# A change to a kernel

A Trainium2 kernel in raw Bass. Each change is traced through the code before it is run; then its result is given, and at the end why.

## The inputs

From the reference program:

~~~python
kernel_name = 'mk_seq_postln_d2_jaxref_r8_37ae21'
~~~

The reference program's inputs, by name, type and shape:

~~~text
L0_attn_x: float32 [4, 1024, 128]
L0_attn_t: float32 [512, 128]
L0_ffn_w_shared_in: float32 [128, 256]
L0_ffn_w_shared_out: float32 [128, 128]
L0_ffn_w1_shared: float32 [128, 256]
L0_ffn_w2: float32 [8, 128, 128]
L0_ffn_w_gate: float32 [128, 8]
L0_ffn_gate_bias: float32 [8]
L1_attn_phazor: float32 [128, 2]
L1_attn_phazor_init: float32 [128, 2]
L1_attn_last_conv_re: float32 [128]
L1_attn_last_conv_im: float32 [128]
L1_ffn_w_shared_in: float32 [128, 256]
L1_ffn_w_shared_out: float32 [128, 128]
L1_ffn_w1_shared: float32 [128, 256]
L1_ffn_w2: float32 [8, 128, 128]
L1_ffn_w_gate: float32 [128, 8]
L1_ffn_gate_bias: float32 [8]
~~~

## The kernel

This version passes the check below. Parts that the changes do not touch are left out, as marked.

~~~python
import numpy as np
import concourse.bass as bass
from concourse import mybir
from contextlib import ExitStack
F32 = mybir.dt.float32
BF16 = mybir.dt.bfloat16
ALU = mybir.AluOpType
ACT = mybir.ActivationFunctionType
AX = mybir.AxisListType
ADD, SUB, MUL = ALU.add, ALU.subtract, ALU.mult
P = 128
BATCH, TIME = 4, 1024
TAPS = 512
CHUNKS = TIME // P
WIDE = BATCH * P
HALF = WIDE // 2
GROUP = 512
TILES = GROUP // P
EXPERTS = 8
# ... lines 20 to 24 left out
HEADS = EXPERTS // 2
UNITS = 2 + 4 * TILES
SCALAR_PAIRS = (0, 1, 2, 3)
# ... lines 28 to 30 left out
def vector_pair(pair):
    return 2 + 2 * HEADS * sum(1 if p in SCALAR_PAIRS else 2 for p in range(pair))
def vector_ops(pair, half, tile):
    return vector_pair(pair) + 2 * HEADS * (half + 1) - 2 + tile + 1
def scalar_ops(pair, tile):
    return 2 * HEADS * SCALAR_PAIRS.index(pair) + HEADS * (tile + 1)
VECTOR_OPS = vector_pair(TILES)
SCALAR_OPS = 2 * HEADS * len(SCALAR_PAIRS)
# ... lines 39 to 67 left out
def constants():
# ... lines 69 to 71 left out
    return {
# ... lines 73 to 76 left out
        "rank": np.tile(np.arange(EXPERTS, 0, -1, dtype=np.float32), (P, 2 * TILES, 1)),
    }
def build(nc, d, out):
    ctx = ExitStack()
    with ctx:
        def sb(name, shape, dt=F32):
            return ctx.enter_context(nc.sbuf_tensor(name, shape, dt))
        def sem(name):
            return ctx.enter_context(nc.semaphore(name))
        xy = sb("xy", [P, CHUNKS, WIDE])
        y_all = xy[:].rearrange("p n (b c) -> p n b c", b=BATCH)
# ... lines 88 to 106 left out
        rank = sb("rank", [P, 2 * TILES, EXPERTS])
# ... lines 108 to 113 left out
        tok1 = sb("tok1", [P, 2, TILES, P])
        x1T = sb("x1T", [P, 2, GROUP])
        tok2 = sb("tok2", [P, 2, TILES, P])
        tok4 = late[0].rearrange("p (g t c) -> p g t c", g=2, t=TILES)
        x2T = sb("x2T", [P, 2, GROUP])
        y = [sb(f"y{l}", [P, 2, TILES, P]) for l in range(2)]
        part = sb("part", [P, 2, HEADS, 2, P])
# ... lines 121 to 125 left out
        NT = 2 * TILES
# ... lines 127 to 130 left out
        NB = [[sb(f"bn{i}_{g}", [P, TILES, 6]) for g in range(2)] for i in range(2)]
        SM = [[sb(f"sm{i}_{g}", [P, TILES, 2]) for g in range(2)] for i in range(2)]
        VE, NM, RS, SH, DM, QM, VR = ([[sb(f"{n}{i}_{g}", [P, TILES]) for g in range(2)] for i in range(2)]
                                      for n in ("ve", "nm", "rs", "shift", "dm", "qm", "vr"))
        stats1, sums1 = sb("stats1", [P, BATCH * NT, 6]), sb("sums1", [P, BATCH * NT, 2])
        nm1, dm1, qm1, vr1, ve1, rs1, sh1 = (sb(n, [P, BATCH, NT])
# ... lines 137 to 140 left out
        phazor, phazor_init, last = sb("phazor", [P, 2]), sb("phazor_init", [P, 2]), sb("last", [P, 2])
# ... lines 142 to 148 left out
        t_ps = [ps[6], ps[7]]
        to_tok, to_ch, route_ps = ps[0], ps[1], ps[0]
        o_ps = [ps[2], ps[3], ps[4], ps[5]]
        def hidden_ps(unit, odd):
            if unit % 2 == 0:
                return ps[6], ps[7]
            first = (2 * odd + 2 * (unit == 1)) % 4
            return o_ps[first], o_ps[first + 1]
        x_loaded = [[sem(f"x_loaded{h}_{n}") for n in range(CHUNKS)] for h in range(2)]
        t_loaded, param_loaded = sem("t_loaded"), sem("param_loaded")
        fwd_loaded = [sem(f"fwd_loaded{i}") for i in range(3)]
        inv_loaded, const_loaded = sem("inv_loaded"), sem("const_loaded")
        weights_loaded = [sem(f"weights_loaded{l}") for l in range(2)]
        set_up = sem("set_up")
        dve_t, fwd_step = sem("dve_t"), [sem(f"fwd_step{h}") for h in range(2)]
        fwd_scaled = sem("fwd_scaled")
        t_block, x_block, t_kept = sem("t_block"), sem("x_block"), sem("t_kept")
        dve_t0 = sem("dve_t0")
        products, spectra, z_block, z_kept = sem("products"), sem("spectra"), sem("z_block"), sem("z_kept")
        dve_inv, pool_inv = sem("dve_inv"), sem("pool_inv")
        pool_col, pool_tab, dve_tab = sem("pool_col"), sem("pool_tab"), sem("dve_tab")
# ... lines 170 to 175 stand in the diff
        gate_done, up_done, silu_done, h_done = (sem(n) for n in ("gate_done", "up_done", "silu_done", "h_done"))
        o_ready, combined, weighed, part_added, y_done = (
            sem(n) for n in ("o_ready", "combined", "weighed", "part_added", "y_done"))
        driven, scanned, turned, added = sem("driven"), sem("scanned"), sem("turned"), sem("added")
        summed = sem("summed")
        tok4_free = [sem(f"tok4_free{g}") for g in range(2)]
        x_dram = d["L0_attn_x"].rearrange("b (n p) c -> p n b c", p=P)
        out_dram = out.rearrange("b (g n p) c -> p b g n c", p=P, g=2)
        T_DVE = ["delta", "re3", "V3", "A", "re1", "re5", "C", "V1", "V5", "Em", "Ep", "Fm", "Fp", "re2", "re4",
                 "k0", "k6"]
        FWD = ["d06", "E", "d24", "D", "s15", "d15", "A", "B", "H", "F", "re1", "re5", "C", "G", "V1", "V5",
               "re3", "V3", "Em", "Ep", "Fm", "Fp", "V2", "V4", "re2", "re4", "k0", "k6"]
        INV_DVE = ["a", "rm", "cc", "sm", "t2", "r", "g", "v", "u", "gv", "m", "s", "um", "o", "q", "t1", "y3",
                   "f", "w", "y2", "y4", "qr", "qm", "y1", "y5", "y7"]
        INV_POOL = ["aR", "p", "e", "ep", "y0", "y6"]
        U_READY = {1: "V1", 5: "V5", 3: "V3", 2: "re2", 4: "re4", 0: "k6"}
        def after(steps, name):
            return steps.index(name) + 1
        GATE_STEPS = 19
        LN_STEPS, LN1_STEPS = TILES + 5, NT + 5
        def s_next(i):
# ... lines 197 to 199 left out
        def ch_use(i):
            if isinstance(i, int) and i == 0:
                return {1: (2, 3), 2: (4, 5), 3: (6, 7)}
            if isinstance(i, int) and i == BATCH - 1:
# ... lines 204 to 206 left out
        def norm_number(norm, b, g):
            return {2: (0, b * 4 + g), 3: (0, b * 4 + 2 + g), 4: (1, b * 2 + g + AHEAD)}[norm]
        def early(n):
            return isinstance(n, int) and n < 2
        def double_tables(engine, queue, done, steps, j):
            n, tmp = 1 << j, table_tmp
            r, i_ = powers[:, j, 0:1], powers[:, j, 1:2]
            def tick(ins):
                steps.append(0)
                ins.then_inc(done, 1)
            if steps:
                queue.wait_ge(done, len(steps))
# ... lines 219 to 222 left out
            queue.wait_ge(done, len(steps))
            tick(engine.tensor_tensor(cosT[:, n:2 * n], cosT[:, n:2 * n], tmp[:, 0:n], SUB))
            tick(engine.tensor_tensor(sinT[:, n:2 * n], sinT[:, n:2 * n], tmp[:, 512:512 + n], ADD))
        def forward_transform(engine, queue, half, part):
            tt, scaled = engine.tensor_tensor, []
            def stt(out, a, factor, b, op0, op1):
                if half == 0:
                    return engine.scalar_tensor_tensor(out, a, factor, b, op0, op1)
                k = {0: 0, 1: 1, 2: 4, 3: 6}[part] + len(scaled)
# ... lines 232 to 242 left out
            if part == 0:
# ... lines 244 to 254 left out
            if part == 1:
# ... lines 256 to 266 left out
            if part == 2:
# ... lines 268 to 275 left out
            if part == 3:
# ... lines 277 to 289 left out
        def _(sp):
            sp.dma_start(t_in, d["L0_attn_t"].rearrange("(n p) c -> p n c", p=P)).then_inc(t_loaded, 16)
            for half in range(2):
                b = 2 * half
                for n in (0, 6, 2, 4, 1, 5, 3, 7):
                    sp.dma_start(y_all[:, n, b:b + 2], x_dram[:, n, b:b + 2]).then_inc(x_loaded[half][n], 16)
                if half == 0:
                    sp.dma_start(fwd[:, 2:4], d["fwd"][:, 2:4]).then_inc(fwd_loaded[1], 16)
                    sp.dma_start(fwd[:, 0:5:4], d["fwd"][:, 0:5:4]).then_inc(fwd_loaded[2], 16)
                    sp.dma_start(inv[:], d["inv"]).then_inc(inv_loaded, 16)
                l, w = half, f"L{half}_ffn_"
                sp.dma_start(w_sin[l][:], d[w + "w_shared_in"]).then_inc(weights_loaded[l], 16)
                sp.dma_start(w_rin[l][:], d[w + "w1_shared"]).then_inc(weights_loaded[l], 16)
                sp.dma_start(w_sout[l][:], d[w + "w_shared_out"]).then_inc(weights_loaded[l], 16)
                sp.dma_start(w_exp[l][:], d[w + "w2"].rearrange("e h c -> h e c")).then_inc(weights_loaded[l], 16)
                sp.dma_start(w_gate[l][:], d[w + "w_gate"]).then_inc(weights_loaded[l], 16)
                sp.dma_start(bias[l][:], d[w + "gate_bias"].partition_broadcast(P)).then_inc(weights_loaded[l], 16)
            for g in range(2):
                sp.sem_inc(tok4_free[g], 16)
            sp.sem_inc(dve_ln[1], AHEAD * LN_STEPS)
            sp.sem_inc(pool_ln[1], AHEAD * 3)
            sp.sem_inc(normed[1], AHEAD)
# ... lines 312 to 317 stand in the diff
            store(BATCH - 1)
            for g in range(2):
                sp.wait_ge(tok4_free[g], 16 * (BATCH + 1))
        @block.tensor
        def _(pe):
            mm = nc.tensor.matmul
            def filter_block(i):
                k = ORDER[i]
                if i >= 2:
                    pe.wait_ge(t_kept, i - 1)
                for o in range(2):
                    for q in range(2):
                        last = mm(t_ps[i % 2][:, o * P:(o + 1) * P], fwd[:, k, 2 * o + q, :], t_u[:, k, q, :],
                                  start=(q == 0), stop=(q == 1))
                last.then_inc(t_block, 1)
            def forward_block(half, i):
                k = ORDER[i]
                pe.wait_ge(fwd_step[half], after(FWD, U_READY[k]))
                if half == 1 and i == 0:
                    pe.wait_ge(combined, VECTOR_OPS)
                    pe.wait_ge(weighed, SCALAR_OPS)
                if i >= 3:
                    pe.wait_ge(products, 24 * half + 4 * (i - 2))
                for o in range(2):
                    for q in range(2):
                        last = mm(x_ps[i % 3][o], fwd[:, k, 2 * o + q, :], u[k][q], start=(q == 0), stop=(q == 1))
                last.then_inc(x_block, 1)
            def inverse_block(half, i):
# ... lines 346 to 353 left out
                for o in range(2):
                    for q in range(2):
                        last = mm(x_ps[i % 3][o], inv[:, k, 2 * o + q, :], spec[k][q], start=(q == 0), stop=(q == 1))
                last.then_inc(z_block, 1)
            def channels(norm, b, g):
                if norm == 1:
                    use = g if isinstance(b, int) and b == 0 else ch_use(b - 1)[1][g]
                else:
                    use = ch_use(b)[norm][g]
                if norm == 1:
                    pe.wait_ge(normed1, b * 2 + g + 1)
                else:
                    stage, n = norm_number(norm, b, g)
                    pe.wait_ge(normed[stage], n + 1)
                if not (isinstance(use, int) and use == 0):
                    pe.wait_ge(ch_copied, use)
                for t in range(TILES):
                    last = nc.tensor.transpose(to_ch[:, t * P:(t + 1) * P], (tok1, tok2, tok3)[norm - 1][:, g, t, :],
                                               ident[:])
                last.then_inc(ch_ready, 1)
            def to_tokens(zT, g, ready, count, read, value):
                pe.wait_ge(ready, count)
                pe.wait_ge(read, value)
                for t in range(TILES):
                    last = nc.tensor.transpose(to_tok[:, t * P:(t + 1) * P], zT[:, g, t * P:(t + 1) * P], ident[:])
                last.then_inc(tok_ready, 1)
            def logits(s, l, xT, use, read=None, value=None):
# ... lines 381 to 383 left out
                for t in range(2 * TILES):
                    last = mm(route_ps[:, t * EXPERTS:(t + 1) * EXPERTS],
                              xT[:, t // TILES, (t % TILES) * P:(t % TILES + 1) * P], w_gate[l][:],
                              start=True, stop=True)
                last.then_inc(logits_done, 1)
            def unit_read(n, u):
                pair, half, tile = (u - 2) // 4, (u - 2) // 2 % 2, u % 2
                if u < 2:
                    pe.wait_ge(combined, n * VECTOR_OPS + u + 1)
                elif half == 1 and pair in SCALAR_PAIRS:
                    pe.wait_ge(weighed, n * SCALAR_OPS + scalar_ops(pair, tile))
                else:
                    pe.wait_ge(combined, n * VECTOR_OPS + vector_ops(pair, half, tile))
            def hidden(s, l, xT, unit, use, last=None, odd=False):
# ... lines 398 to 401 left out
                if unit == 2 or unit == 0 and not (isinstance(s, int) and s == 0):
                    pe.wait_ge(h_done, s * 4 + unit - 1)
                elif kind == 1 and isinstance(last, str) and last == "spectra":
# ... lines 405 to 407 left out
                elif kind == 1 and isinstance(last, str):
                    pe.wait_ge(h_done, s * 4 + unit - 3)
                elif kind == 1 and last is not None:
                    unit_read(last, UNITS - 5 + unit)
                    unit_read(last, UNITS - 4 + unit)
                elif kind == 1:
                    pe.wait_ge(z_kept, 12 if isinstance(s, int) and s == 0 else 24)
                mm(gate_ps[:], w[:, 0:P], xT[:, g, :], start=True, stop=True).then_inc(gate_done, 1)
                mm(up_ps[:], w[:, P:2 * P], xT[:, g, :], start=True, stop=True).then_inc(up_done, 1)
            def experts(s, l, odd, hooks, after=None):
# ... lines 418 to 427 left out
                for g in range(2):
                    o = bank(unit)
                    for t in range(TILES):
                        last = mm(o[:, t * P:(t + 1) * P], h_shared[l][:, g, t * P:(t + 1) * P], w_sout[l][:],
                                  start=True, stop=True)
                    last.then_inc(o_ready, 1)
                    unit += 1
                for pair in range(TILES):
                    if pair in hooks:
                        hooks[pair]()
                    for half in range(2):
                        w = w_exp[l][:, half * HEADS:(half + 1) * HEADS, :].rearrange("p e c -> p (e c)")
                        for tile in range(2):
                            g, t = pair // 2, 2 * (pair % 2) + tile
# ... lines 442 to 444 left out
            def tokens3(i, g, s):
                if g == 0:
                    to_tokens(zT, 0, added, i * 2 + 1, dve_gate, s * GATE_STEPS + 1)
                else:
                    to_tokens(zT, 1, added, i * 2 + 2, normed[0], norm_number(3, i, 0)[1] + 1)
            def experts0(i):
                experts(s_next(i), 0, True, {0: lambda: channels(3, i, 0), 2: lambda: channels(3, i, 1)})
                logits(s_next(i) + 1, 1, x3T, ch_use(i)[3][1] + 1, normed[0], norm_number(3, i, 1)[1] + 1)
            def start():
# ... lines 454 to 458 left out
                for unit in range(4):
                    hidden(1, 0, x1T, unit, ch_use(0)[1][1] + 1, last="spectra")
# ... lines 461 to 468 left out
            def body(i, more=True):
                ch = ch_use(i)
                for unit in range(4):
                    hidden(s_mid(i), 1, x3T, unit, i * 6 + 2, last=s_mid(i) - 1, odd=True)
                    if unit == 1:
                        channels(2, i, 0)
                if more:
                    channels(1, i + 1, 0)
                    for unit in range(4):
                        hidden(s_next(i), 0, x1T, unit, ch[1][unit // 2] + 1, last="hidden", odd=True)
# ... lines 479 to 510 left out
            with pe.Fori(1, BATCH - 1) as i:
                body(i)
            body(BATCH - 1, more=False)
            final, use = 2 * BATCH - 1, ch_use(BATCH - 1)[3][0]
            for unit in range(4):
                if unit == 2:
                    channels(3, BATCH - 1, 1)
                    logits(final, 1, x3T, use + 2, normed[0], norm_number(3, BATCH - 1, 1)[1] + 1)
                hidden(final, 1, x3T, unit, use + 1 + unit // 2, last=final - 1)
            experts(final, 1, True, {}, after=final)
        @block.scalar
        def _(act):
            act.dma_start(phazor[:], d["L1_attn_phazor"]).then_inc(param_loaded, 16)
            act.dma_start(phazor_init[:], d["L1_attn_phazor_init"]).then_inc(param_loaded, 16)
            act.dma_start(last[:, 0:1], d["L1_attn_last_conv_re"].rearrange("(p o) -> p o", o=1)).then_inc(param_loaded, 16)
            act.dma_start(last[:, 1:2], d["L1_attn_last_conv_im"].rearrange("(p o) -> p o", o=1)).then_inc(param_loaded, 16)
            act.dma_start(fwd[:, 1:6:4], d["fwd"][:, 1:6:4]).then_inc(fwd_loaded[0], 16)
            act.dma_start(bin0[:], d["bin0"]).then_inc(const_loaded, 16)
            act.dma_start(ident[:], d["ident"]).then_inc(const_loaded, 16)
            act.dma_start(rank[:], d["rank"]).then_inc(const_loaded, 16)
            for i, k in enumerate(ORDER[:-1]):
                act.wait_ge(t_block, i + 1)
                nc.scalar.activation(t_spec[:, k], t_ps[i % 2][:, 0:2 * P].rearrange("p (a c) -> p a c", a=2),
                                     ACT.Copy).then_inc(t_kept, 1)
            def keep_inverse(half, i):
                act.wait_ge(z_block, 6 * half + i + 1)
                for o in range(2):
                    nc.scalar.activation(z[ORDER[i]][o], x_ps[i % 3][o], ACT.Copy).then_inc(z_kept, 1)
            def normalise1(b, g):
                act.wait_ge(pool_ln1, (b + 1) * 3)
                for t in range(TILES):
                    chunk = g * TILES + t
# ... lines 543 to 554 stand in the diff
                last.then_inc(normed[stage], 1)
            def copy_channels(xT, g, use):
                act.wait_ge(ch_ready, use + 1)
                nc.scalar.activation(xT[:, g, :], to_ch[:], ACT.Copy).then_inc(ch_copied, 1)
            def silu(s, unit, odd=False, first=False):
                act.wait_ge(gate_done, s * 4 + unit + 1)
                if not (first and unit < 2):
                    act.wait_ge(h_done, s * 4 + unit - 1)
                nc.scalar.activation(sil[:, unit % 2, :], hidden_ps(unit, odd)[0][:], ACT.Silu).then_inc(silu_done, 1)
            def exponentials(s):
                act.wait_ge(dve_gate, s * GATE_STEPS + 3)
                nc.scalar.activation(expo[:], logit[:], ACT.Exp).then_inc(exp_done, 1)
            def weigh(s, l, odd, pair, first=False):
                turn = SCALAR_PAIRS.index(pair)
                act.wait_ge(dve_gate, (s + 1) * GATE_STEPS)
                if not (first and turn < 2):
                    act.wait_ge(y_done, s * len(SCALAR_PAIRS) + turn - 1)
                for tile in range(2):
                    act.wait_ge(o_ready, s * UNITS + 2 + 4 * pair + 2 + tile + 1)
                    for e in range(HEADS, EXPERTS):
                        nc.scalar.activation(part[:, (turn + odd * len(SCALAR_PAIRS)) % 2, e - HEADS, tile, :],
                                             expert_out(odd, 1, tile, e), ACT.Copy,
                                             scale=gate_w[l][:, 2 * pair + tile, e:e + 1]).then_inc(weighed, 1)
            def experts0(i, mid=True):
# ... lines 579 to 581 left out
                if not mid:
                    normalise(3, i, 1)
                weigh(s, 0, True, 1)
                if mid:
                    normalise(4, i - 1, 0)
                weigh(s, 0, True, 2)
                copy_channels(x3T, 1, ch[3][1])
                if mid:
                    normalise(4, i - 1, 1)
                weigh(s, 0, True, 3)
                normalise(2, i + 1, 0)
            def start():
# ... lines 594 to 602 left out
                normalise(2, 0, 0)
                copy_channels(x2T, 0, ch[2][0])
                normalise(2, 0, 1)
# ... lines 606 to 611 left out
                normalise(3, 0, 0)
                experts0(0, mid=False)
            def body(i, more=True):
# ... lines 615 to 628 left out
                normalise(2, i, 1)
# ... lines 630 to 637 left out
                normalise(3, i, 0)
# ... lines 639 to 643 left out
                normalise(3, i, 1)
# ... lines 645 to 647 left out
                keep_inverse(0, n)
            normalise1(0, 0)
            normalise1(0, 1)
            copy_channels(x1T, 0, 0)
            copy_channels(x1T, 1, 1)
            exponentials(0)
            silu(0, 0, odd=True, first=True)
            silu(0, 1, odd=True, first=True)
            silu(0, 2, odd=True)
            silu(0, 3, odd=True)
            start()
            with act.Fori(1, BATCH - 1) as i:
                body(i)
            body(BATCH - 1, more=False)
            final, use = 2 * BATCH - 1, ch_use(BATCH - 1)[3][0]
            silu(final, 0)
            silu(final, 1)
            copy_channels(x3T, 1, use + 1)
            exponentials(final)
            silu(final, 2)
            silu(final, 3)
            for g in range(2):
# ... lines 670 to 677 stand in the diff
            nc.gpsimd.memset(half_neg[:], -0.5).then_inc(set_up, 1)
            nc.gpsimd.memset(eps[:], EPS).then_inc(set_up, 1)
            nc.gpsimd.memset(half_pos[:], 0.5).then_inc(set_up, 1)
            nc.gpsimd.memset(euler[:], float(np.e)).then_inc(set_up, 1)
            pool.wait_ge(param_loaded, 16 * 4)
            pool.wait_ge(set_up, 4)
            def step(ins, n):
                ins.then_inc(pool_col, 1)
                pool.wait_ge(pool_col, n)
            step(tt(col[:, 0:2], phazor[:], phazor[:], MUL), 1)
            step(tt(col[:, 2:3], col[:, 0:1], col[:, 1:2], ADD), 2)
            step(tt(col[:, 3:4], col[:, 2:3], half_pos[:, 0:1], ALU.pow), 3)
            step(tt(col[:, 4:5], col[:, 2:3], half_neg[:, 0:1], ALU.pow), 4)
            step(ts_(powers[:, 0, 0:2], phazor[:], col[:, 4:5], None, MUL), 5)
            step(ts_(col[:, 5:6], col[:, 3:4], -1.0, None, MUL), 6)
            step(tt(col[:, 6:7], euler[:, 0:1], col[:, 5:6], ALU.pow), 7)
            def tick(ins):
                tab.append(0)
                ins.then_inc(pool_tab, 1)
            tab = []
            zr, zi = powers[:, :, 0], powers[:, :, 1]
            tick(nc.gpsimd.memset(cosT[:, 0:1], 1.0))
            tick(nc.gpsimd.memset(sinT[:, 0:1], 0.0))
            for j in range(9):
# ... lines 702 to 705 left out
                tick(ts_(powers[:, j + 1, 1:2], r, i_, 2.0, MUL, MUL))
# ... lines 707 to 711 left out
            tick(tt(col[:, 8:9], last[:, 1:2], i_, MUL))
            tick(tt(col[:, 9:10], last[:, 1:2], r, MUL))
            tick(tt(col[:, 12:13], last[:, 0:1], r, MUL))
            tick(tt(col[:, 13:14], last[:, 0:1], i_, MUL))
# ... lines 716 to 724 left out
            def inverse_share(half):
# ... lines 726 to 728 left out
                done, kept = half * len(INV_POOL), 12 * half
# ... lines 730 to 736 left out
                pool.wait_ge(pool_inv, done + after(INV_POOL, "e"))
                tt(ep, e, p, ADD).then_inc(pool_inv, 1)
                pool.wait_ge(pool_inv, done + after(INV_POOL, "ep"))
# ... lines 740 to 748 left out
            def scale_shift(norm, b, g):
                stage, n = norm_number(norm, b, g)
                if not early(n):
                    pool.wait_ge(normed[stage], n - 1)
                pool.wait_ge(dve_ln[stage], (n + 1) * LN_STEPS)
                tt(VE[stage][g][:], VR[stage][g][:], eps[:, 0:TILES], ADD).then_inc(pool_ln[stage], 1)
                pool.wait_ge(pool_ln[stage], n * 3 + 1)
                tt(RS[stage][g][:], VE[stage][g][:], half_neg[:, 0:TILES], ALU.pow).then_inc(pool_ln[stage], 1)
                pool.wait_ge(pool_ln[stage], n * 3 + 2)
                tt(SH[stage][g][:], NM[stage][g][:], RS[stage][g][:], MUL).then_inc(pool_ln[stage], 1)
            def add_parts(s, l, odd, pair):
                turn = SCALAR_PAIRS.index(pair)
                p, done = part[:, (turn + odd * len(SCALAR_PAIRS)) % 2], (s * len(SCALAR_PAIRS) + turn) * 2
                pool.wait_ge(weighed, s * SCALAR_OPS + scalar_ops(pair, 1))
                tt(p[:, 0:2], p[:, 0:2], p[:, 2:4], ADD).then_inc(part_added, 1)
                pool.wait_ge(part_added, done + 1)
                tt(p[:, 0], p[:, 0], p[:, 1], ADD).then_inc(part_added, 1)
                pool.wait_ge(part_added, done + 2)
                pool.wait_ge(combined, s * VECTOR_OPS + vector_ops(pair, 0, 1))
                out_ = y[l][:, pair // 2, 2 * (pair % 2):2 * (pair % 2) + 2, :]
                tt(out_, out_, p[:, 0], ADD).then_inc(y_done, 1)
# ... lines 770 to 783 left out
            def experts0(i, mid=True):
                add_parts(s_next(i), 0, True, 0)
                if mid:
                    scale_shift(4, i - 1, 0)
                else:
                    scale_shift(3, i, 1)
                add_parts(s_next(i), 0, True, 1)
                if mid:
                    scale_shift(4, i - 1, 1)
# ... lines 793 to 795 left out
                scale_shift(2, i + 1, 0)
# ... lines 797 to 799 left out
            def start():
# ... lines 801 to 803 left out
                scale_shift(2, 0, 0)
                add_parts(0, 0, False, 3)
                for n in range(BLOCKS):
                    product_sums(1, n)
                    if n == 1:
                        scale_shift(2, 0, 1)
# ... lines 810 to 814 left out
                scale_shift(3, 0, 0)
                inverse_share(1)
                experts0(0, mid=False)
            def body(i, more=True):
                ch = ch_use(i)
                drive_state(i, 0, ch[2][0] + 1)
                scale_shift(2, i, 1)
# ... lines 822 to 825 left out
                turn_state(i, 1)
                scale_shift(3, i, 0)
                if more:
                    add_parts(s_mid(i), 1, False, 0)
                add_parts(s_mid(i), 1, False, 1)
                add_parts(s_mid(i), 1, False, 2)
                scale_shift(3, i, 1)
                add_parts(s_mid(i), 1, False, 3)
                if more:
                    experts0(i)
                else:
                    scale_shift(4, i - 1, 0)
                    scale_shift(4, i - 1, 1)
            for n in range(BLOCKS):
                product_sums(0, n)
            inverse_share(0)
            scale_shift1(0)
            scale_shift1(1)
            for quarter in range(4):
                forward_transform(nc.gpsimd, pool, 1, quarter)
            start()
            with pool.Fori(1, BATCH - 1) as i:
# ... lines 848 to 858 stand in the diff
            t = [t_in[:, n, :] for n in range(4)]
            A, C, Em, Ep = (t_w[:, i, :] for i in range(4))
            U = [[t_u[:, k, i, :] for i in range(2)] for k in range(BLOCKS)]
            dve.wait_ge(t_loaded, 16)
            ts_(t[0][0:1, :], t[0][0:1, :], 1.0, None, ADD).then_inc(dve_t, 1)
            dve.wait_ge(dve_t, after(T_DVE, "delta"))
            tt(U[3][0], t[0], t[2], SUB).then_inc(dve_t, 1)
            tt(U[3][1], t[1], t[3], SUB).then_inc(dve_t, 1)
            stt(A, t[2], 0.5, t[0], MUL, ADD).then_inc(dve_t, 1)
            dve.wait_ge(dve_t, after(T_DVE, "A"))
            stt(U[1][0], t[1], ROOT, A, MUL, ADD).then_inc(dve_t, 1)
            stt(U[5][0], t[1], -ROOT, A, MUL, ADD).then_inc(dve_t, 1)
            stt(C, t[1], 0.5, t[3], MUL, ADD).then_inc(dve_t, 1)
            dve.wait_ge(dve_t, after(T_DVE, "C"))
            stt(U[1][1], t[2], ROOT, C, MUL, ADD).then_inc(dve_t, 1)
            stt(U[5][1], t[2], -ROOT, C, MUL, ADD).then_inc(dve_t, 1)
            tt(Em, t[0], t[3], SUB).then_inc(dve_t, 1)
            tt(Ep, t[0], t[3], ADD).then_inc(dve_t, 1)
            tt(U[4][1], t[1], t[2], SUB).then_inc(dve_t, 1)
            tt(U[2][1], t[1], t[2], ADD).then_inc(dve_t, 1)
            dve.wait_ge(dve_t, after(T_DVE, "Fp"))
            stt(U[2][0], U[4][1], 0.5, Em, MUL, ADD).then_inc(dve_t, 1)
# ... lines 881 to 883 left out
            def keep_filter0():
# ... lines 885 to 889 left out
                ts_(t_spec[:, 0, 1, :], ti, bin0[:, 1:2], None, MUL).then_inc(dve_t0, 1)
                ts_(t_spec0[:, 1, :], ti, bin0[:, 0:1], None, MUL).then_inc(dve_t0, 1)
# ... lines 892 to 961 left out
            def moments1(b):
# ... lines 963 to 966 left out
                done = b * LN1_STEPS + NT
                dve.wait_ge(dve_ln1, done)
                tt(sums, even, odd, ADD).then_inc(dve_ln1, 1)
                tt(dm1[:, b], even[:, :, 0], odd[:, :, 0], SUB).then_inc(dve_ln1, 1)
                dve.wait_ge(dve_ln1, done + 1)
                ts_(nm1[:, b], sums[:, :, 0], -0.5, None, MUL).then_inc(dve_ln1, 1)
                dve.wait_ge(dve_ln1, done + 2)
                stt(qm1[:, b], dm1[:, b], 0.25, dm1[:, b], MUL, MUL).then_inc(dve_ln1, 1)
                dve.wait_ge(dve_ln1, done + 4)
                stt(vr1[:, b], sums[:, :, 1], 1.0 / P, qm1[:, b], MUL, ADD).then_inc(dve_ln1, 1)
            def moments(norm, b, g, s=None):
                stage, n = norm_number(norm, b, g)
                if norm == 3:
                    dve.wait_ge(tok_ready, b * 2 + g + 1)
                else:
                    dve.wait_ge(y_done, s * len(SCALAR_PAIRS) + sum(p // 2 <= g for p in SCALAR_PAIRS))
                    if g == 1:
                        dve.wait_ge(combined, (s + 1) * VECTOR_OPS)
                for t_ in range(TILES):
                    if norm == 3:
                        source = to_tok[:, t_ * P:(t_ + 1) * P]
                    else:
                        source = y[norm // 2 - 1][:, g, t_, :]
                    nc.vector.bn_stats(NB[stage][g][:, t_, :], source).then_inc(dve_ln[stage], 1)
                done = n * LN_STEPS
                even, odd = NB[stage][g][:, :, 1:3], NB[stage][g][:, :, 4:6]
                dve.wait_ge(dve_ln[stage], done + 4)
                tt(SM[stage][g][:], even, odd, ADD).then_inc(dve_ln[stage], 1)
                tt(DM[stage][g][:], even[:, :, 0], odd[:, :, 0], SUB).then_inc(dve_ln[stage], 1)
                if not early(n):
                    dve.wait_ge(pool_ln[stage], (n - 1) * 3)
                dve.wait_ge(dve_ln[stage], done + 5)
                ts_(NM[stage][g][:], SM[stage][g][:, :, 0], -0.5, None, MUL).then_inc(dve_ln[stage], 1)
                dve.wait_ge(dve_ln[stage], done + 6)
                stt(QM[stage][g][:], DM[stage][g][:], 0.25, DM[stage][g][:], MUL, MUL).then_inc(dve_ln[stage], 1)
                dve.wait_ge(dve_ln[stage], done + 8)
                stt(VR[stage][g][:], SM[stage][g][:, :, 1], 1.0 / P, QM[stage][g][:], MUL,
                    ADD).then_inc(dve_ln[stage], 1)
# ... lines 1005 to 1023 left out
            def route_pick(s, i, values):
                done = s * GATE_STEPS + 7 + 6 * i
                dve.wait_ge(dve_gate, done)
                tt(key[:], values[:], spread(peak2[:]), ALU.is_equal).then_inc(dve_gate, 1)
                dve.wait_ge(dve_gate, done + 1)
                tt(key[:], key[:], rank[:], MUL).then_inc(dve_gate, 1)
                dve.wait_ge(dve_gate, done + 2)
                nc.vector.tensor_reduce(top[:], key[:], AX.X, ALU.max).then_inc(dve_gate, 1)
                dve.wait_ge(dve_gate, done + 3)
# ... lines 1033 to 1043 left out
            def route(s, l, part):
                if part == 0:
                    route_softmax(s)
                elif part == 1:
                    route_pick(s, 0, prob)
                elif part == 2:
                    route_rest(s)
                elif part == 3:
                    route_pick(s, 1, rest)
                elif part == 4:
# ... lines 1054 to 1058 left out
                dst = (h_shared, h_routed)[kind][l]
                tt(dst[:, g, :], hidden_ps(unit, odd)[1][:], sil[:, kind, :], MUL).then_inc(h_done, 1)
            def start_sum(s, l, odd, g, x, norm=None):
                dve.wait_ge(o_ready, s * UNITS + g + 1)
                if norm is not None:
                    dve.wait_ge(normed[norm[0]], norm[1] + 1)
                tt(y[l][:, g], o_ps[(g + 2 * odd) % 4][:].rearrange("p (t c) -> p t c", t=TILES), x[:, g],
                   ADD).then_inc(combined, 1)
            def combine(s, l, odd, pair):
                if pair == 0:
                    dve.wait_ge(dve_gate, (s + 1) * GATE_STEPS)
                done = vector_pair(pair)
                for half in range(1 if pair in SCALAR_PAIRS else 2):
                    for e in range(half * HEADS, (half + 1) * HEADS):
                        for tile in range(2):
                            if e % HEADS == 0:
                                dve.wait_ge(o_ready, s * UNITS + 2 + 4 * pair + 2 * half + tile + 1)
                            if e == 0:
                                dve.wait_ge(combined, s * VECTOR_OPS + 2)
                            else:
                                dve.wait_ge(combined, s * VECTOR_OPS + done - 1)
                            sum_ = y[l][:, pair // 2, 2 * (pair % 2) + tile, :]
# ... lines 1081 to 1086 stand in the diff
                    dve.wait_ge(driven, i * 4 + 2 * g + part + 1)
                    start = col[:, 10 + part:11 + part] if g == 0 else state[part][:, lo - 1:lo]
                    nc.vector.tensor_tensor_scan(state[part][:, lo:hi], col[:, 6:7].to_broadcast([P, GROUP]),
                                                 drive[part][:, lo:hi], start, MUL, ADD).then_inc(scanned, 1)
            def add_state(i, g):
                lo, hi = g * GROUP, (g + 1) * GROUP
                dve.wait_ge(turned, i * 4 + 2 * g + 2)
                tt(drive[0][:, lo:hi], drive[0][:, lo:hi], drive[1][:, lo:hi], SUB).then_inc(summed, 1)
                dve.wait_ge(summed, i * 2 + g + 1)
                tt(zT[:, g, :], drive[0][:, lo:hi], x2T[:, g, :], ADD).then_inc(added, 1)
            table_steps = []
            def table_tick(ins):
                table_steps.append(0)
                ins.then_inc(dve_tab, 1)
            def large_tables():
                dve.wait_ge(pool_tab, TAB_STEPS)
                for j in range(SMALL_TABLES, 10):
                    double_tables(nc.vector, dve, dve_tab, table_steps, j)
            def input_factors():
                tmp = table_tmp
                pr, pi = phazor_init[:, 0:1], phazor_init[:, 1:2]
                dve.wait_ge(dve_tab, len(table_steps))
                table_tick(ts_(in_re[:], cosT[:], pr, None, MUL))
                table_tick(ts_(in_im[:], cosT[:], pi, None, MUL))
                table_tick(ts_(tmp, sinT[:], pr, None, MUL))
                dve.wait_ge(dve_tab, len(table_steps) - 2)
                table_tick(stt(in_re[:], sinT[:], pi, in_re[:], MUL, ADD))
                dve.wait_ge(dve_tab, len(table_steps) - 1)
                table_tick(tt(in_im[:], in_im[:], tmp, SUB))
                assert len(table_steps) == DVE_TAB_STEPS, len(table_steps)
            def experts0(i, mid=True):
                s = s_next(i)
                for g in range(2):
                    start_sum(s, 0, True, g, tok1, norm_number(2, i, g))
                combine(s, 0, True, 0)
                if not mid:
                    moments(3, i, 1)
                if mid:
                    moments(4, i - 1, 0, s_mid(i))
                    moments(4, i - 1, 1, s_mid(i))
                combine(s, 0, True, 1)
                if not mid:
                    moments1(2)
                combine(s, 0, True, 2)
                if not mid:
                    moments1(3)
                moments(2, i + 1, 0, s)
                combine(s, 0, True, 3)
                route_shift(s + 1, 1)
            def start():
                for g in range(2):
                    start_sum(0, 0, False, g, tok1)
# ... lines 1139 to 1147 stand in the diff
                        moments(2, 0, 1, 0)
                for unit in range(4):
                    hidden(1, 0, unit)
                    if unit == 1:
                        scan_state(0, 0)
                route_shift(1, 0)
                scan_state(0, 1)
                add_state(0, 0)
                route(1, 0, 0)
                add_state(0, 1)
                for part in range(1, 5):
                    route(1, 0, part)
                moments(3, 0, 0)
                inverse_transform(1)
                dve.wait_ge(pool_inv, 2 * len(INV_POOL))
                dve.wait_ge(dve_inv, 2 * len(INV_DVE))
                experts0(0, mid=False)
            def body(i, more=True):
                hidden(s_mid(i), 1, 0, odd=True)
                hidden(s_mid(i), 1, 1, odd=True)
                moments(2, i, 1, s_mid(i) - 1)
                hidden(s_mid(i), 1, 2, odd=True)
# ... lines 1170 to 1186 left out
                for g in range(2):
                    start_sum(s_mid(i), 1, False, g, tok3, norm_number(4, i - 2, g))
                if more:
                    moments(3, i, 0)
                combine(s_mid(i), 1, False, 0)
                if more:
                    add_state(i, 1)
                    route(s_next(i), 0, 0)
                else:
                    add_state(i, 0)
                    scan_state(i, 1)
                combine(s_mid(i), 1, False, 1)
                if more:
                    route(s_next(i), 0, 1)
                    route(s_next(i), 0, 2)
                else:
                    moments(3, i, 0)
                    add_state(i, 1)
                combine(s_mid(i), 1, False, 2)
                moments(3, i, 1)
                combine(s_mid(i), 1, False, 3)
                if more:
                    route(s_next(i), 0, 3)
                    route(s_next(i), 0, 4)
                    experts0(i)
# ... lines 1212 to 1219 stand in the diff
                multiply_spectra(0, n)
            inverse_transform(0)
            dve.wait_ge(pool_inv, len(INV_POOL))
            dve.wait_ge(dve_inv, len(INV_DVE))
            moments1(0)
            moments1(1)
            large_tables()
            dve.wait_ge(weights_loaded[0], 16 * 6)
            route_shift(0, 0)
            for unit in range(4):
                route(0, 0, unit)
                hidden(0, 0, unit, odd=True)
            route(0, 0, 4)
            dve.wait_ge(weights_loaded[1], 16 * 6)
            start()
            with dve.Fori(1, BATCH - 1) as i:
                body(i)
            body(BATCH - 1, more=False)
            final = 2 * BATCH - 1
            hidden(final, 1, 0)
            hidden(final, 1, 1)
            route_shift(final, 1)
            route(final, 1, 0)
            route(final, 1, 1)
            hidden(final, 1, 2)
            route(final, 1, 2)
            hidden(final, 1, 3)
            route(final, 1, 3)
            route(final, 1, 4)
            for g in range(2):
                start_sum(final, 1, True, g, tok3, norm_number(4, BATCH - 2, g))
            for pair in range(4):
# ... lines 1252 to 1258 stand in the diff
          "L1_ffn_w_gate", "L1_ffn_gate_bias"]
def kernel(**inputs):
    import concourse.bacc as bacc
    from concourse.bass_utils import run_bass_kernel_spmd
    nc = bacc.Bacc("TRN2", target_bir_lowering=False, num_devices=1)
    arrays, aps = {}, {}
    for name, value in [(n, inputs[n]) for n in INPUTS] + list(constants().items()):
        a = np.ascontiguousarray(value)
        arrays[f"in_{name}"] = a
        aps[name] = nc.dram_tensor(f"in_{name}", a.shape, mybir.dt.from_np(a.dtype), kind="ExternalInput").ap()
    out = nc.dram_tensor("out_0", (BATCH, TIME, P), F32, kind="ExternalOutput").ap()
    build(nc, aps, out)
    r = run_bass_kernel_spmd(nc, [arrays], core_ids=[0])
    return r.results[0]["out_0"]
~~~

## The check

Each version is built for the chip and then run in the instruction-level simulator with its race detector on. The run must end, and the outputs must be finite and agree with the reference within bounds. A version can fail by a data race, a semaphore race, a deadlock, NaN or inf, wrong values, a read of memory that it has not written, or a refusal by the build. The simulator fills memory that was never written with NaN and refuses most reads of bytes that still belong to an earlier tile.

## Change 1, to the kernel above

~~~diff
--- before.py
+++ after.py
@@ -170,6 +170,7 @@
         dve_ln = [sem(f"dve_ln_set{i}") for i in range(2)]
         pool_ln = [sem(f"pool_ln_set{i}") for i in range(2)]
         normed = [sem(f"normed_set{i}") for i in range(2)]
+        normed_last = sem("normed_last")
         dve_ln1, pool_ln1, normed1 = sem("dve_ln1"), sem("pool_ln1"), sem("normed1")
         tok_ready, ch_ready, ch_copied = sem("tok_ready"), sem("ch_ready"), sem("ch_copied")
         logits_done, dve_gate, exp_done = (sem(n) for n in ("logits_done", "dve_gate", "exp_done"))
@@ -312,6 +313,8 @@
             def store(b):
                 for g in range(2):
                     sp.wait_ge(normed[1], norm_number(4, b, g)[1] + 1)
+                    if isinstance(b, int) and g == 1:
+                        sp.wait_ge(normed_last, 1)
                     sp.dma_start(out_dram[:, b, g], tok4[:, g]).then_inc(tok4_free[g], 16)
             with sp.Fori(1, BATCH) as i:
                 store(i - 1)
@@ -543,12 +546,12 @@
                     last = nc.scalar.activation(tok1[:, g, t, :], y_all[:, chunk, b, :], ACT.Identity,
                                                 bias=sh1[:, b, chunk:chunk + 1], scale=rs1[:, b, chunk:chunk + 1])
                 last.then_inc(normed1, 1)
-            def normalise(norm, b, g):
+            def normalise(norm, b, g, tiles=TILES):
                 stage, n = norm_number(norm, b, g)
                 if norm == 4:
                     act.wait_ge(tok4_free[g], (b + 1) * 16)
                 act.wait_ge(pool_ln[stage], (n + 1) * 3)
-                for t in range(TILES):
+                for t in range(tiles):
                     source = {2: y[0][:, g, t, :], 3: to_tok[:, t * P:(t + 1) * P], 4: y[1][:, g, t, :]}[norm]
                     last = nc.scalar.activation((tok2, tok3, tok4)[norm - 2][:, g, t, :], source, ACT.Identity,
                                                 bias=SH[stage][g][:, t:t + 1], scale=RS[stage][g][:, t:t + 1])
@@ -670,8 +673,8 @@
                 normalise(4, BATCH - 2, g)
             for pair in SCALAR_PAIRS:
                 weigh(final, 1, True, pair)
-            for g in range(2):
-                normalise(4, BATCH - 1, g)
+            normalise(4, BATCH - 1, 0)
+            normalise(4, BATCH - 1, 1, tiles=2)
         @block.gpsimd
         def _(pool):
             tt, ts_ = nc.gpsimd.tensor_tensor, nc.gpsimd.tensor_scalar
@@ -848,11 +851,10 @@
                 body(i)
             body(BATCH - 1, more=False)
             final = 2 * BATCH - 1
-            for pair in range(4):
-                if pair == 3:
-                    scale_shift(4, BATCH - 1, 0)
+            for pair in range(3):
                 add_parts(final, 1, True, pair)
-            scale_shift(4, BATCH - 1, 1)
+            for g in range(2):
+                scale_shift(4, BATCH - 1, g)
         @block.vector
         def _(dve):
             tt, ts_, stt = nc.vector.tensor_tensor, nc.vector.tensor_scalar, nc.vector.scalar_tensor_tensor
@@ -1081,6 +1083,27 @@
                             stt(sum_, expert_out(odd, half, tile, e), gate_w[l][:, 2 * pair + tile, e:e + 1], sum_,
                                 MUL, ADD).then_inc(combined, 1)
                             done += 1
+            def add_last_parts(s):
+                p, done = part[:, (SCALAR_PAIRS.index(3) + len(SCALAR_PAIRS)) % 2], (s + 1) * 2 * len(SCALAR_PAIRS) - 2
+                dve.wait_ge(y_done, (s + 1) * len(SCALAR_PAIRS) - 1)
+                for tile in range(2):
+                    dve.wait_ge(weighed, s * SCALAR_OPS + scalar_ops(3, tile))
+                    tt(p[:, 0:2, tile], p[:, 0:2, tile], p[:, 2:4, tile], ADD).then_inc(part_added, 1)
+                    dve.wait_ge(part_added, done + 3 * tile + 1)
+                    tt(p[:, 0, tile], p[:, 0, tile], p[:, 1, tile], ADD).then_inc(part_added, 1)
+                    dve.wait_ge(part_added, done + 3 * tile + 2)
+                    dve.wait_ge(combined, s * VECTOR_OPS + vector_ops(3, 0, tile))
+                    out_ = y[1][:, 1, 2 + tile, :]
+                    tt(out_, out_, p[:, 0, tile], ADD).then_inc((part_added, y_done)[tile], 1)
+                dve.wait_ge(part_added, done + 3)
+            def normalise_last(b):
+                stage, n = norm_number(4, b, 1)
+                dve.wait_ge(tok4_free[1], (b + 1) * 16)
+                dve.wait_ge(pool_ln[stage], (n + 1) * 3)
+                for t_ in range(2, TILES):
+                    last = ts_(tok4[:, 1, t_, :], y[1][:, 1, t_, :], RS[stage][1][:, t_:t_ + 1],
+                               SH[stage][1][:, t_:t_ + 1], MUL, ADD)
+                last.then_inc(normed_last, 1)
             def scan_state(i, g):
                 lo, hi = g * GROUP, (g + 1) * GROUP
                 for part in range(2):
@@ -1139,9 +1162,9 @@
                 combine(0, 0, False, 0)
                 combine(0, 0, False, 1)
                 combine(0, 0, False, 2)
+                input_factors()
                 moments(2, 0, 0, 0)
                 combine(0, 0, False, 3)
-                input_factors()
                 for n in range(BLOCKS):
                     multiply_spectra(1, n)
                     if n == 1:
@@ -1212,8 +1235,8 @@
                 else:
                     moments(4, i - 1, 0, s_mid(i))
                     moments(4, i - 1, 1, s_mid(i))
-            for part in range(4):
-                forward_transform(nc.vector, dve, 0, part)
+            for quarter in range(4):
+                forward_transform(nc.vector, dve, 0, quarter)
             for n in range(BLOCKS):
                 if n == BLOCKS - 1:
                     keep_filter0()
@@ -1252,7 +1275,9 @@
                 combine(final, 1, True, pair)
                 if pair == 2:
                     moments(4, BATCH - 1, 0, final)
+            add_last_parts(final)
             moments(4, BATCH - 1, 1, final)
+            normalise_last(BATCH - 1)
 INPUTS = ["L0_attn_x", "L0_attn_t", "L0_ffn_w_shared_in", "L0_ffn_w_shared_out", "L0_ffn_w1_shared", "L0_ffn_w2",
           "L0_ffn_w_gate", "L0_ffn_gate_bias", "L1_attn_phazor", "L1_attn_phazor_init", "L1_attn_last_conv_re",
           "L1_attn_last_conv_im", "L1_ffn_w_shared_in", "L1_ffn_w_shared_out", "L1_ffn_w1_shared", "L1_ffn_w2",
~~~

### Trace

1. The hunks, in the order of the diff.
- A new semaphore `normed_last`.
- `store` gets an extra wait on `normed_last` when `b` is a Python int and `g == 1`.
- `normalise` gets a `tiles` argument.
- The final ACT calls become `normalise(4, BATCH - 1, 0)` and `normalise(4, BATCH - 1, 1, tiles=2)`.
- Pool's final section handles pairs 0 to 2 only, then both `scale_shift` calls.
- New DVE functions `add_last_parts` (`part`, `y[1]`, `part_added`, `y_done`) and `normalise_last` (`tok4`, `y[1]`, `RS`, `SH`).
- `input_factors()` in `start` moves ahead of `moments(2, 0, 0, 0)` and `combine(0, 0, False, 3)`.
- The DVE loop variable `part` becomes `quarter`.
- The two new functions are called at the DVE tail, around `moments(4, BATCH - 1, 1, final)`.

2. Does `part` in `add_last_parts` name the buffer? Any assignment to `part` in the DVE function body would make it local there, and the closure would get an integer. The old line `for part in range(4):` did that and is now `for quarter in range(4):`. The other printed loops, in `scan_state` and in `start`, bind it inside nested functions, and `route` has it as a parameter. Name resolves to `sb("part", [P, 2, HEADS, 2, P])`.

3. Slot and shapes. DVE takes `(SCALAR_PAIRS.index(3) + len(SCALAR_PAIRS)) % 2` = 7 % 2 = 1. The ACT `weigh(final, 1, True, 3)` uses `(3 + 1*4) % 2` = 1, the same slot. `p` is [P, 4, 2, P], so `p[:, 0:2, tile]` and `p[:, 2:4, tile]` are both [P, 2, P], and the output coincides exactly with the first input. `y[1][:, 1, 2 + tile, :]` matches Pool's old slice for pair 3: group 1, tiles 2 and 3.

4. Counts of `part_added`. Final s = 7. Pool's pair 2 has done = (28 + 2)*2 = 60 and ends at 62. DVE has done = 8*2*4 - 2 = 62. Tile 0: increments to 63, waits 63, increments to 64, waits 64, and the sum into `y` makes 65. Tile 1: increments to 66, waits done+3+1 = 66, increments to 67, waits 67, and its sum goes to `y_done`. The last wait is for 65, the tile 0 sum. Every threshold equals the number of increments issued by then.

5. Can Pool's and DVE's increments of `part_added` mix? DVE first waits for `y_done` at 8*4 - 1 = 31. Pool gives that increment at the end of pair 2, after its own wait for 62. Pool touches `part_added` no more. Ordered.

6. `y_done` now has two writers as well. Pool makes 29, 30 and 31; DVE makes 32. ACT's waits are 27 to 30 for turns 0 to 3. The wait for 30 precedes the activations that DVE awaits through `weighed`, so the DVE increment comes after it. DVE's own wait for 30 in `moments(4, 3, 0, 7)` is earlier in its program, and `moments(4, 3, 1, 7)` needs 28 + 4 = 32. No wait can be met by a foreign increment.

7. Data readiness for the last parts. `weighed` thresholds are 7*32 + 28 and 7*32 + 32; `weigh` issues four activations for tile 0, then four for tile 1, so these are exact. `vector_ops(3, 0, tile)` = 26 + 8 - 2 + tile + 1 = 33 and 34, and the last expert of `combine` increments in that order. ACT overwrites slot 1 only after `y_done` 30, when Pool has finished pair 1. The DVE additions therefore read complete partial sums.

8. Does `moments` for group 1 read all of `y[1][:, 1]`? Tiles 0 and 1 come from Pool pair 2, covered by 31. Tile 2 is covered by the wait for `part_added` 65, tile 3 by `y_done` 32. All four tiles are waited for explicitly, which matters because the Trainium skill, on its VectorE page, warns that the pipeline drain does not make a same-engine read-after-write safe.

9. Could the tail lock? Pool after pair 2 waits for the moments of group 0, which need only pairs 0 and 1. ACT's pair 2 needs 29, pair 3 needs 30, and both come from Pool's first two adds. ACT then waits in `normalise(4, 3, 0)`, but all weighing is already issued, so DVE can run `add_last_parts`. The calls `norm_number(4, i - 2, g)` at i = 1 use n from 0, so AHEAD is 2; for b = 3 the numbers are 8 and 9. `scale_shift` waits for `normed[1]` 7 and 8, given by the normalise calls of batch 2. DVE's `pool_ln[1]` wait of 8*3 = 24 is met by number 7. No cycle.

10. `normalise_last`: `tok4_free[1]` must reach 64, which is the 16 given at the start plus the three stores of batches 0 to 2. `pool_ln[1]` must reach 30, the third operation of number 9; RS was finished before, since Pool waits n*3 + 2 before SH. The formula is y*RS + SH, the same as ACT's `scale` and `bias`; both scalars are fp32 [P, 1], and `ts_` has the argument order of `ts_(powers[:, j + 1, 1:2], r, i_, 2.0, MUL, MUL)`. The output and input are SBUF, legal for this engine.

11. Only the second of the two DVE writes increments `normed_last`. Is tile 2 landed then? The skill calls the VectorE queue strict FIFO and its flush makes the next operation start after the pipe empties; the increment fires on completion of the later instruction. The two writes do not depend on each other, so the read-after-write warning does not touch them. The reader is SP's DMA, behind that completion.

12. The store of batch 3, group 1 waits for `normed[1]` 10 (ACT tiles 0 and 1) and `normed_last` 1 (DVE tiles 2 and 3). In the Fori, `i - 1` is no Python int, so batches 0 to 2 do not take the new wait; there ACT still writes four tiles. ACT and DVE write disjoint tiles of `tok4`. The last wait of SP for 80 still counts both stores.

13. `input_factors` in its earlier place reads `cosT`, `sinT` and `phazor_init`, finished before by `large_tables` and the parameter load, and waits only on `dve_tab`, its own counter. The step count in its assert is unchanged. Does anything passed over use `in_re`, `in_im` or `table_tmp`? `moments(2, 0, 0, 0)` and `combine` touch `y`, the norm statistics, PSUM and `gate_w`. The declarations of the three buffers are left out, so an alias cannot be examined; no printed line shows one.

14. Weighing. Every printed threshold, slot and slice closes. The riskiest new access is the DVE read of tile 2 of `y[1]` in the last moments, closed by `dve.wait_ge(part_added, done + 3)`. The leftover doubt is the storage behind the moved `input_factors`. The forecast is a pass.

Verdict before the run: it passes the check (chance of passing: 85 in 100).

### Result

The version passed the check.

## Why change 1 passed

A near version failed with a semaphore race:

~~~text
SemaphoreRace: DVE (I-4456) increments semaphore 166:part_added from 62 to 63 and is not ordered after Pool (I-2622)'s wait for it >= 61, which can be met by Pool (I-2620) (incremented it to 61) and also by this update: on hardware the wait may pass after either.
~~~

From that version to this one:

~~~diff
--- before.py
+++ after.py
@@ -1086,4 +1086,5 @@
             def add_last_parts(s):
                 p, done = part[:, (SCALAR_PAIRS.index(3) + len(SCALAR_PAIRS)) % 2], (s + 1) * 2 * len(SCALAR_PAIRS) - 2
+                dve.wait_ge(y_done, (s + 1) * len(SCALAR_PAIRS) - 1)
                 for tile in range(2):
                     dve.wait_ge(weighed, s * SCALAR_OPS + scalar_ops(3, tile))
@@ -1162,7 +1163,7 @@
                 combine(0, 0, False, 1)
                 combine(0, 0, False, 2)
+                input_factors()
                 moments(2, 0, 0, 0)
                 combine(0, 0, False, 3)
-                input_factors()
                 for n in range(BLOCKS):
                     multiply_spectra(1, n)
~~~

The weakest place is `part_added`, which now has two incrementing engines. Pool's `add_parts` for pair 2 of `final` has `done` = (7*4 + 2)*2 = 60: it increments to 61, waits for 61, increments to 62, waits for 62, and only then issues the sum whose completion raises `y_done` to 31. DVE's first increment in `add_last_parts` takes the semaphore from 62 to 63.

The line that keeps this right is `dve.wait_ge(y_done, (s + 1) * len(SCALAR_PAIRS) - 1)`, a wait for 31. Pool has passed both its waits before it issues that sum, so every DVE increment comes after them.

The near version lacks that line. Its message names exactly this pair: DVE's update from 62 to 63 is not ordered after Pool's wait for `>= 61`. The wait for `weighed` gave no such order, because it follows ACT, and ACT's pair 3 asks only for `y_done` 30. The rule comes from the message: a wait that can be met by one engine's increment must not also be open to being met by a second engine's unordered increment in its place. The two versions also differ in where `input_factors()` stands; that move touches `dve_tab`, not `part_added`, and has no part in the message.

The trace in hindsight. The forecast was right. Step 5 decided it: it put the wait for 31 against Pool's last wait for 62 and found the order that the near version lacked. Step 4's counts, 62 to 67, recount correctly, and so do step 6's `y_done` values and step 10's 64 and 30. One sentence of step 4 is false: not every threshold equals the increments issued by then, because the last wait is for 65 after 67 have been issued. The wait for 66 already needs the tile 0 sum, so the read that step 14 credits to `dve.wait_ge(part_added, done + 3)` was closed before that line; the slip does no harm to the forecast. Step 13 left a doubt over `in_re`, `in_im` and `table_tmp`, whose declarations are left out; the pass settles it for the simulator, while the chip is not run. Step 11 rested on the skill's FIFO and flush account for VectorE, and left out that page's remark that a next operation that is not held starts earlier, so its flush argument is too strong; the simulator accepted the single `normed_last` increment.

To carry over. When work that increments a semaphore moves to a second engine, check, for every wait the old engine makes on that semaphore, that the new engine's first increment is ordered after the wait or after the increments that the wait counts.
